# A change to a kernel

A Trainium2 kernel in raw Bass. Each change is traced through the code before it is run; then its result is given, and at the end why.

## The inputs

From the reference program:

~~~python
kernel_name = 'mk_recurrent_d1_jaxref_r8_971093'
_drawn_inputs = setup_inputs
def setup_inputs(seed: int=0):
    np.random.seed(seed)
    _w = jnp.asarray
    def _L0_attn_setup():
        import jax, jax.numpy as jnp
        import numpy as np
        B, C, D, H = (2, 256, 128, 16)
        HE = D // H
        key = jax.random.key(seed)
        k1, k2, k3, k4, k5 = jax.random.split(key, 5)
        s = 0.02
        return {'x': jax.random.normal(k1, (B, C, D), dtype=jnp.float32), 'Wqkv': jax.random.normal(k2, (HE, 3 * HE), dtype=jnp.float32) * s, 'bqkv': jax.random.normal(k3, (3 * HE,), dtype=jnp.float32) * s, 'Wr': jax.random.normal(k4, (D, D), dtype=jnp.float32) * s, 'br': jax.random.normal(k5, (D,), dtype=jnp.float32) * s}
    _L0_attn_in = _L0_attn_setup()
    def _L0_ffn_setup():
        import jax, jax.numpy as jnp
        import numpy as np
        FP8_MAX = 448.0
        key = jax.random.key(seed)
        k_x, k_w, k_b = jax.random.split(key, 3)
        B, S, IN, OUT = (4, 1024, 128, 128)
        x = jax.random.normal(k_x, (B, S, IN), dtype=jnp.float32)
        w_fp32 = jax.random.normal(k_w, (OUT, IN), dtype=jnp.float32)
        weight_fp8 = w_fp32.astype(jnp.float8_e4m3fn).astype(jnp.float32)
        bias = jax.random.normal(k_b, (OUT,), dtype=jnp.float32)
        input_scale = jnp.ones((1,), dtype=jnp.float32)
        weight_scale = jnp.ones((1,), dtype=jnp.float32)
        return {'x': x, 'weight_fp8': weight_fp8, 'bias': bias, 'input_scale': input_scale, 'weight_scale': weight_scale}
    _L0_ffn_in = _L0_ffn_setup()
    _d = {'L0_attn_x': _L0_attn_in['x'], 'L0_attn_Wqkv': _L0_attn_in['Wqkv'], 'L0_attn_bqkv': _L0_attn_in['bqkv'], 'L0_attn_Wr': _L0_attn_in['Wr'], 'L0_attn_br': _L0_attn_in['br'], 'L0_ffn_weight_fp8': _L0_ffn_in['weight_fp8'], 'L0_ffn_bias': _L0_ffn_in['bias'], 'L0_ffn_input_scale': _L0_ffn_in['input_scale'], 'L0_ffn_weight_scale': _L0_ffn_in['weight_scale']}
    _x0 = _d['L0_attn_x']
    _d['L0_attn_x'] = jax.random.normal(jax.random.fold_in(jax.random.key(seed), 1), (4, 1024, 128), dtype=_x0.dtype)
    del _x0
    return _d
def setup_inputs(seed=0):
    import zlib
    import numpy as np
    out = dict(_drawn_inputs(seed))
    spreads = {}
    factors = {'L0_attn_Wqkv': 8.0, 'L0_ffn_bias': 4.136}
    for name, (base, spread) in spreads.items():
        noise = np.random.default_rng([zlib.crc32(name.encode()), seed]).standard_normal(out[name].shape)
        drawn = base * np.exp(spread * noise) if base else spread * noise
        out[name] = jnp.asarray(drawn.astype(out[name].dtype))
    for name, factor in factors.items():
        out[name] = (out[name] * factor).astype(out[name].dtype)
    return out
~~~

## The kernel

This version passes the check below. Parts that the changes do not touch are left out, as marked.

~~~python
from contextlib import ExitStack
import numpy as np
import concourse.bass as bass
from concourse import mybir
F32 = mybir.dt.float32
BF16 = mybir.dt.bfloat16
FP8 = mybir.dt.float8e4
I32 = mybir.dt.int32
ALU = mybir.AluOpType
ACT = mybir.ActivationFunctionType
AX = mybir.AxisListType
P = 128
B, C, D, H = 4, 1024, 128, 16
HE = D // H
TOK = B * C
NBLK = TOK // P
CB = C // P
G = 4
NG = H // G
STEPS = B * NG
PT = 512
PB = PT // P
PIECES = TOK // PT
KEPT = 2 * CB
HELD = KEPT // PB
OPS = 3
NP3 = 3
ROWS = NP3 * NP3 * HE
MROW = 96
VC = HE + 1
VLANE = 16
EARLY = 4 * P + 4
SCALE = float(1.0 / np.sqrt(np.float32(HE)))
EPS = 1e-5
FP8_MAX = 448.0
TWO_ONES = float(np.array([0x3F803F80], np.uint32).view(np.float32)[0])
FINE = 16.0
MEASURED = ((PB, CB), (0, PB), (CB, 2 * CB), (2 * CB, NBLK))
XS = 3
WARM = 20
KEY_ORDER = (0, 3, 6, 7, 4, 5, 1, 2)
DIAG_GAP = (2, 3)
def score_units():
    units = []
    for half in (1, 0):
        blocks, rest = range(half * 4, half * 4 + 4), []
        for i in reversed(blocks):
            nk, first = i % 4, i - i % 4
            if nk:
                per = 2 if i == 1 else 4 // nk
                rest += [(False, i, tuple(range(h, h + per)), first, nk) for h in range(0, G, per)]
        for i in reversed(blocks):
            if i >= 4:
# ... lines 54 to 59 left out
def attend_units():
    units = []
    for half, kbs in ((1, KEY_ORDER), (0, (0, 1, 2, 3))):
        for kb in kbs:
            q0 = max(half * PT, kb * P)
            n = (half + 1) * PT - q0
            per = 2 if half == 0 and n == P else PT // n
            units += [(half, kb, tuple(range(h, h + per)), q0, n) for h in range(0, G, per)]
    return units
def buffer(n, t, slots, units):
    return (units * t + n) % slots
def slot_before(n, t, slots, units):
    return divmod(units * t + n - slots, units)
SU = score_units()
AU = attend_units()
NSU, NAU = len(SU), len(AU)
assert NSU == NAU
NSD = sum(u[0] for u in SU)
NSR = NSU - NSD
HALF1 = max(n for n, u in enumerate(SU) if u[1] >= 4) + 1
HALF1_R = sum(not u[0] for u in SU[:HALF1])
LOWER = min(n for n, u in enumerate(SU) if u[3] < 4)
AHALF1 = sum(u[0] for u in AU)
AKEYS0 = min(n for n, u in enumerate(AU) if u[1] < 4)
PV = [(1, kb) for kb in KEY_ORDER] + [(0, kb) for kb in range(4)]
NPV = len(PV)
NPV1 = sum(half for half, _ in PV)
PV_UNITS = [[n for n, u in enumerate(AU) if (u[0], u[1]) == pv] for pv in PV]
PV_OF = [PV.index((u[0], u[1])) for u in AU]
MASKED = [n for n, (half, kb, _, q0, _) in enumerate(AU) if q0 == kb * P]
NMASK = len(MASKED)
RING = 13
SBANKS, STBANKS = 3, 3
PV_AT = ((10, 15, 17, 19, 19, 22, 30, 33, 37, 42, 42, 42), (7, 10, 17, 17, 24, 24, 30, 30, 37, 40, 42, 43))
SU_AT = (1, 1, 2, 3, 4, 5, 6, 7, 8, 8, 10, 11, 11, 12, 14, 14, 15, 16, 17, 18, 19, 20, 22, 23, 25, 26, 26, 27, 27, 29, 30, 31, 32, 33, 34, 34, 35, 38, 38)
assert all(at > units[-1] for ats in PV_AT for at, units in zip(ats, PV_UNITS))
def first_units():
    units = []
    for half in (1, 0):
        low = 4 * half
        groups = [((low + 1, low, 1), (low + 3, low, 3)), ((low + 2, low, 2),)]
        if half:
            groups += [((i, 0, 4),) for i in (7, 6)]
        groups.append(tuple((i, i, 1) for i in range(low, low + 4)))
        if half:
            groups += [((i, 0, 4),) for i in (5, 4)]
        units += [(half, h, blocks) for blocks in groups for h in range(G)]
    return units
FIRST_BANKS = ((0, 1, 2, 3), (4, 0, 1, 2), (3, 4, 5, 6), (0, 1, 2, 3), (4, 5, 6, 0), (1, 2, 3, 4), (5, 6, 0, 1),
               (2, 0, 1, 6), (2, 0, 1, 6), (2, 0, 1, 6))
def first_bank(n):
    return FIRST_BANKS[n // G][n % G]
FU = first_units()
NFU = len(FU)
FU_DIAG = [n for n, u in enumerate(FU) if u[2][0][0] == u[2][0][1]]
NFR = NFU - len(FU_DIAG)
FHALF1 = sum(u[0] for u in FU)
FHALF1_R = FHALF1 - 4
FKEYS0 = min(n for n, u in enumerate(FU) if u[2][0][1] < 4)
def first_reduced(n):
    return sum(m not in FU_DIAG for m in range(n + 1))
def first_before(bank, n):
    return max([m for m in range(n) if first_bank(m) == bank], default=-1)
def scores_ended(t):
    return 0 if t == 0 else NFU + NSU * (t - 1)
def row_turn(half, t):
    return 2 * t + (0 if half else 1)
def reduced_ended(t):
    return 0 if t == 0 else NFR + NSR * (t - 1)
DIAG_DONE = [n for n, u in enumerate(SU) if u[0]][1::2]
MASK_DELAY = 0
MASK_AFTER = {min(n + MASK_DELAY, (HALF1 if n < HALF1 else NSU) - 1): k for k, n in enumerate(DIAG_DONE)}
DIAG_DELAY = 6
DIAG_AFTER = {min(n + DIAG_DELAY, (HALF1 if n < HALF1 else NSU) - 1): k for k, n in enumerate(DIAG_DONE)}
LAST_FINISH = {35: ['divide', 'times'], 36: ['fill ot'], 37: ['read ot']}
LEFT_FINISH = [('read ot', 1), ('divide', 1), ('store', 0), ('times', 1), ('store', 1), ('read y', 0), ('fill y', 0), ('add', 0), ('read y', 1), ('fill ot', 1), ('fill y', 1), ('add', 1)]
PREPARE = {'norm': 0, 'fill xt': 5, 'read xt': 4, 'scan': 13, 'fill q': 12, 'read q': 12, 'mid q': 15, 'low q': 18, 'fill k': 15, 'read k': 19, 'mid k': 23, 'low k': 23, 'split': 24, 'scale': 65, 'fill v': 41, 'read v': 40, 'fill suf': 54, 'read suf': 54}
FFN = {'halve': 16, 'near': 29, 'far': 41, 'fill ffn': 59, 'read ffn': 58, 'tanh': 61, 'gate': 61}
FINISH = {'divide': 28, 'times': 51, 'fill ot': 65, 'read ot': 65, 'fill y': 68, 'read y': 68, 'add': 68, 'store': 62}
AT = ({'max 0': 3, 'fill out 0': 7, 'read out 0': 7, 'fill rows 0': 10, 'read rows 0': 10, 'v': 14, 'fill rows 1': 32, 'read rows 1': 32, 'fill out 1': 24, 'read out 1': 33, 'weight 0': 13, 'weight 1': 28, 'parts 0': 7, 'parts 1': 25, 'load 1': 5, 'load 0': 34}, {'max 0': 5, 'fill out 0': 5, 'read out 0': 5, 'fill rows 0': 8, 'read rows 0': 10, 'v': 15, 'fill rows 1': 32, 'read rows 1': 32, 'fill out 1': 32, 'read out 1': 30, 'weight 0': 5, 'weight 1': 38, 'parts 0': 3, 'parts 1': 25, 'load 1': 3, 'load 0': 10})
def step_order(parity):
    order, at = [], AT[parity]
    def products(n):
        for back in (1, 0):
            for m in range(NPV):
                if PV_AT[(parity + back) % 2][m] == n + back * NAU:
                    order.append((-back, "PV", m))
                    if m + 1 in (NPV1, NPV):
                        order.append((-back, "SUMS", PV[m][0]))
    for n in range(NAU):
        order.append((0, "AU", n))
        for m in range(NSU):
            if SU_AT[m] == n:
                order.append((1, "SU", m))
                if m == HALF1 - 1:
                    order.append((1, "MAX", 1))
        products(n)
        if n == at["max 0"]:
            order.append((0, "MAX", 0))
        for half in range(2):
            if n == at[f"weight {half}"]:
                order.append((half, "WEIGHT", half))
            if n == at[f"parts {half}"]:
                order.append((half, "PARTS", half))
        for step, what, half in ((0, "rows", 0), (1, "rows", 1), (-1, "out", 0), (0, "out", 1)):
            for kind in ("FILL", "READ"):
                if n == at[f"{kind.lower()} {what} {half}"]:
                    order.append((step, kind, what, half))
        order += [(0, "FFN", stage) for stage, at in FFN.items() if at == n + parity * NAU]
        order += [(0, "PREPARE", stage) for stage, at in PREPARE.items() if at == n + parity * NAU]
        order += [(0, "FINISH", stage) for stage, at in FINISH.items() if at == n + parity * NAU]
        if n == at["v"]:
            order.append((1, "LOADV"))
        for half in range(2):
            if n == at[f"load {half}"]:
                order.append((2, "LOAD", half))
    return order
ORDER = [step_order(0), step_order(1)]
PAIRS = STEPS // 2
LAST = STEPS - 1
AHEAD = PIECES // B
SPLIT = 16 * 2 * NP3
def pieces_for(u):
    return min(u + AHEAD, PIECES) if isinstance(u, int) else u + AHEAD
def later(count, least=1):
    return not isinstance(count, int) or count >= least
def later_than_loop(p):
    return isinstance(p, int) and p >= PIECES - AHEAD
def sums_turn(half, t):
    return t + 1 + (t == LAST and half == 0)
def without(what, of, t):
    return t != LAST and (what == "SUMS" and of[0] == 1 or of[:1] == ["out"] and of[1] == 1)
def rest(n):
    for (stage, p), at in BETWEEN.items():
        if at == n:
            if stage in AHEAD_OF:
                what, *of = AHEAD_OF[stage]
                yield what, 0, 0, of
            else:
                yield "SETUP" if stage in ONCE else "PREPARE", p, None, [stage]
def events(u):
    for par in range(2):
        for step, what, *of in ORDER[par]:
            if what == "AU" and (u, par, of[0]) in MEASURE:
                yield "SETUP", MEASURE[u, par, of[0]], None, ["measure"]
            if what == "AU" and (u, par, of[0]) == STATISTICS:
                yield "SETUP", 3, None, ["statistics"]
            if what in ("PREPARE", "FINISH"):
                p = u + (AHEAD if what == "PREPARE" else -AHEAD)
                if not isinstance(u, int) or 0 <= p < PIECES:
                    yield what, p, None, of
            elif what == "FFN":
                yield what, u, None, of
            else:
                its = u + (par + step) // 2
                if 0 <= its < PAIRS and not without(what, of, 2 * u + par + step):
                    yield what, its, (par + step) % 2, of
            if u == 0 and par == 0 and what == "AU":
                yield from rest(NFU + of[0])
            if u == PAIRS - 1 and par == 1 and what == "AU":
                for stage in LAST_FINISH.get(of[0], ()):
                    yield "FINISH", PIECES - AHEAD, None, [stage]
FIRST = [('PREPARE', 'fill xt', 0), ('SETUP', 'measure', 0), ('SETUP', 'statistics', 0), ('PREPARE', 'read xt', 0), ('PREPARE', 'read a', 0), ('PREPARE', 'norm', 0), ('SETUP', 'measure', 1), ('SETUP', 'v zero', 0), ('PREPARE', 'fill a', 0), ('PREPARE', 'fill b', 0), ('PREPARE', 'read b', 0), ('SETUP', 'statistics', 1), ('PREPARE', 'norm', 1)]
BETWEEN = {('measure', 4): 16, ('mask', 1): 25, ('measure', 5): 29, ('statistics', 2): 30, ('mid q', 1): 7, ('statistics', 3): 37, ('read suf', 1): 55, ('fill v', 1): 43, ('weights', 0): 25, ('mask', 3): 38, ('diag', 0): 27, ('scale', 0): 21, ('load', 0): 14, ('read xt', 1): 2, ('third k', 1): 18, ('read k', 0): 2, ('mid k', 0): 4, ('read v', 1): 43, ('mask', 2): 34, ('spread', 0): 11, ('fill rows', 1): 30, ('parts', 1): 31, ('low k', 0): 7, ('fill a', 1): 4, ('fill v', 0): 37, ('counts', 0): 44, ('max', 1): 28, ('read q', 0): -1, ('others', 1): 50, ('low k', 1): 21, ('others', 0): 31, ('first', 0): -1, ('measure', 3): 6, ('read a', 1): 4, ('read b', 1): 9, ('fill q', 0): -1, ('fill suf', 0): 47, ('scan', 1): 53, ('mid q', 0): -1, ('scan', 0): 39, ('third q', 1): 13, ('read suf', 0): 47, ('fill q', 1): 7, ('first', 1): 10, ('second', 1): 28, ('fill k', 1): 11, ('read v', 0): 40, ('diag', 3): 43, ('fill xt', 1): 3, ('low q', 0): -1, ('diag', 1): 27, ('fill suf', 1): 55, ('scale', 1): 48, ('load', 1): 22, ('measure', 6): 29, ('mid k', 1): 8, ('weight', 1): 45, ('diag', 2): 37, ('low q', 1): 20, ('v', 0): 46, ('read rows', 1): 35, ('read k', 1): 10, ('fill k', 0): 2, ('second', 0): 21, ('mask', 0): 13, ('load', 2): 25, ('load', 3): 36, ('third q', 0): 4, ('measure', 2): 3, ('third k', 0): 10, ('fill b', 1): 4, ('read q', 1): 9}
ONCE = ("measure", "statistics", "weights", "counts", "first", "second", "others", "spread", "load", "mask", "diag")
AHEAD_OF = {"max": ("MAX", 1), "weight": ("WEIGHT", 1), "parts": ("PARTS", 1), "fill rows": ("FILL", "rows", 1),
            "read rows": ("READ", "rows", 1), "v": ("LOADV",)}
MEASURE = {}
STATISTICS = None
def events_ahead():
    for what, stage, p in FIRST:
        yield what, p, None, [stage]
    yield from rest(-1)
    for n in range(NFU):
        yield "FIRST", 0, 0, [n]
        yield from rest(n)
def events_left():
    for step, what, *of in ORDER[0]:
        if step == -1:
            yield what, PAIRS - 1, 1, of
    for stage, which in LEFT_FINISH:
        yield "FINISH", PIECES - AHEAD + which, None, [stage]
def program(nc, x, early, late, out):
    ctx = ExitStack()
    with ctx:
        def sb(name, shape, dt=F32):
            return ctx.enter_context(nc.sbuf_tensor(name, shape, dt))
        def ps(name, shape, dt=F32):
            return ctx.enter_context(nc.psum_tensor(name, shape, dt))
        sems = {}
        def sem(name):
            sems[name] = ctx.enter_context(nc.semaphore(name))
            return sems[name]
        split_dram = nc.dram_tensor("split_dram", (2, H, HE, NP3, NP3, TOK), BF16, kind="Internal").ap()
        x_all = sb("x_all", [P, NBLK, D])
        gate = sb("gate", [P, KEPT, D])
        v_all = sb("v_all", [P, KEPT, H, VC])
        num = sb("num", [P, KEPT, H, VC])
        q_op = sb("q_op", [P, OPS, G, C], BF16)
        k_op = sb("k_op", [P, OPS, G, C], BF16)
        v_op = sb("v_op", [P, 2, CB, G, 48])
        probs = sb("probs", [P, RING, PT])
        diag = sb("diag", [P, 2, 2, G, P])
        ident = sb("ident", [P, P])
        identb = sb("identb", [P, P], BF16)
        w_early = sb("w_early", [P, EARLY])
        w_late = sb("w_late", [P, 6 * P + 2])
        wbd = [w_early[:, 0:P], w_early[:, P:2 * P], w_late[:, 0:P]]
        bqk = w_early[:, 2 * P:2 * P + 2]
        wab = [w_early[:, 2 * P + 2:3 * P + 2], w_early[:, 3 * P + 2:4 * P + 2]]
        bab = w_early[:, 4 * P + 2:4 * P + 4]
        wr_sb, br_sb, bv_wide, wf_raw, bf_sb = (w_late[:, P * n:P * (n + 1)] for n in range(1, 6))
        isc, wsc = w_late[:, 6 * P:6 * P + 1], w_late[:, 6 * P + 1:6 * P + 2]
        by_sb = sb("by_sb", [P, D])
        wf_dq = sb("wf_dq", [P, D])
        wf_t = sb("wf_t", [P, D])
        risc = sb("risc", [P, 1])
        stats = sb("stats", [P, NBLK, 6])
        mean2 = sb("mean2", [P, NBLK])
        mean = sb("mean", [P, NBLK])
# ... lines 280 to 324 left out
        def first_bank_of(kind, p):
            return (st_ps[:, 0, :], st_ps[:, 1, :], st_ps[:, 2, :], pv_ps[:, :])[2 * p + (kind == "b")]
        def xt_bank(p):
            return pv_ps[:, :] if isinstance(p, int) and p == 1 else mix_ps[:, :]
# ... lines 329 to 343 left out
        S = sems
        block = ctx.enter_context(nc.Block())
        def wait_apart(engine, semaphore, value):
            engine.wait_ge(semaphore, value)
            engine.sem_inc(S["waited"], 1)
        def piece_block(p):
            return 8 * (p // 2) + 4 * (1 - p % 2)
        def kept_block(p):
            return 8 * (p % HELD // 2) + 4 * (1 - p % 2)
        def kept_batch(u):
            return CB * (step_batch(u) % 2)
        def piece_carry(p):
            return p + p // 2
        def parts(p):
            if isinstance(p, int) and p == 1:
                return qk_p1[:, :, :, :]
            return qk_p[:, :, :, :]
        def floats(p, side):
            return (y1, y2, z, th)[2 * p + side][:, :, :].rearrange("p n d -> p (n d)")
        def first_scores_bank(n):
            bank = first_bank(n)
            if bank == SBANKS + STBANKS:
                return pv_ps[:, :]
            return s_ps[:, bank, :] if bank < SBANKS else st_ps[:, bank - SBANKS, :]
        def first_rows_bank(h):
            return st_ps[:, h, :] if h < STBANKS else mix_ps[:, :]
        def turned(p):
            return y3[:, :, :].rearrange("p n d -> p (n d)") if isinstance(p, int) and p == 1 else xn_t[:, :]
        def products(engine, stage, p):
            if stage == "times":
                mine = num[:, bass.ds(kept_block(p), PB), :, :]
                if later(p):
                    engine.wait_ge(S["ot_full"], p)
                engine.wait_ge(S["den_inverted"], p + 1)
                engine.tensor_tensor(o_p[:, :, :].rearrange("p n (h e) -> p n h e", e=HE), mine[:, :, :, 0:HE],
                                     rden[:, :, :].rearrange("p n (h a) -> p n h a", a=1)
                                     .to_broadcast([P, PB, H, HE]), ALU.mult).then_inc(S["o_done"], 1)
            elif stage == "add":
                blk = piece_block(p)
                engine.wait_ge(S["y1_done"], p + 1)
                engine.wait_ge(S["gate_done"], p + 1)
                if later(p):
                    engine.wait_ge(S["y3_done"], p)
                engine.tensor_tensor(y2[:, :, :], y1[:, :, :], gate[:, bass.ds(kept_block(p), PB), :], ALU.mult)\
                    .then_inc(S["y2_done"], 1)
                engine.wait_ge(S["y2_done"], p + 1)
                if later(p):
                    engine.wait_ge(S["stored"], 16 * p)
                else:
                    engine.wait_ge(S["v_full"], AHEAD)
                    engine.wait_ge(S["scanned"], AHEAD)
                    engine.wait_ge(S["xs_done"], AHEAD)
                engine.tensor_tensor(y3[:, :, :], y2[:, :, :], x_all[:, bass.ds(blk, PB), :], ALU.add)\
                    .then_inc(S["y3_done"], 1)
        def first_operands(engine, stage, p, done):
            first, end = {"first": (0, 1), "second": (1, 2), "others": (2, NG)}[stage]
            tok, lanes, heads = P * piece_block(p), slice(HE * G * first, HE * G * end), slice(G * first, G * end)
            for c, ready in enumerate(("qk_hi", "qk_mid", "qk_low")):
                for side in range(2):
                    engine.wait_ge(S[ready], 2 * p + side + 1)
                    rows = split_dram[0, heads, :, c, :, bass.ds(tok, PT)] if side == 0 else \
                        split_dram[1, heads, :, :, c, bass.ds(tok, PT)]
                    part = parts(p)[lanes, side, c, :].rearrange("l (n t) -> l n t", n=1)
                    engine.dma_start(rows.rearrange("h f n t -> (h f) n t"),
                                     part.to_broadcast([lanes.stop - lanes.start, NP3, PT])).then_inc(S[done], 16)
        def load_rows(engine, half, t):
            engine.wait_ge(S["rows_copied"], row_turn(half, t))
            engine.dma_start(q_op[MROW:MROW + NP3, t % OPS, :, half * PT:(half + 1) * PT], top_t[:, half, :])\
                .then_inc(S["rows_loaded"], 16)
        def step_batch(u):
            return u // 2
        def step_head(u, par):
            return 8 * (u % 2) + 4 * par
        def run(engine, do):
            def pair(u):
                for event in events(u):
                    do(*event)
            for event in events_ahead():
                do(*event)
            for u in range(PAIRS):
                pair(u)
            for event in events_left():
                do(*event)
        @block.sync
        def _(sp):
            x_v = x
            x_parts = ((PB, CB), (0, PB), (CB, 2 * CB), (2 * CB, 3 * CB), (3 * CB, 4 * CB))
            for n, (first, end) in enumerate(x_parts):
                sp.dma_start(x_all[:, first:end, :], x_v[:, first:end, :]).then_inc(S[f"x_loaded{n}"], 16)
            sp.wait_ge(S["zeros_set"], 2)
            for op in (q_op, k_op):
                for n in range(1, OPS):
                    sp.dma_start(op[64:P, n, :, :], q_op[64:P, 0, :, :]).then_inc(S["zeros_spread"], 16)
            def store_split(p):
                tok = P * piece_block(p)
                for side in range(2):
                    wait_apart(sp, S["qk_low"], 2 * p + side + 1)
                    for c in range(NP3):
                        rows = split_dram[0, :, :, :, c, bass.ds(tok, PT)] if side == 0 else \
                            split_dram[1, :, :, c, :, bass.ds(tok, PT)]
                        sp.dma_start(rows.rearrange("h f c t -> (h f) c t"), parts(p)[:, side, :, :])\
                            .then_inc(S["split_stored"], 16)
            def spread_rows():
                sp.wait_ge(S["rows_set"], 1)
                sp.wait_ge(S["zeros_spread"], 16 * 2 * (OPS - 1))
                for n in range(1, OPS):
                    sp.dma_start(k_op[MROW:MROW + NP3, n, :, :], k_op[MROW:MROW + NP3, 0, :, :])\
                        .then_inc(S["rows_spread"], 16)
            def load_operands(half, u, par):
# ... lines 453 to 457 left out
                if t < NG:
                    stage = ("first", "second", "others", "others")[t]
                    sp.wait_ge(S[f"{stage}_stored0"], SPLIT)
                    if not half:
                        sp.wait_ge(S[f"{stage}_stored1"], SPLIT)
                else:
# ... lines 464 to 469 left out
                for side, op in enumerate((q_op, k_op)):
                    rows = split_dram[side, bass.ds(head, G), :, :, :, bass.ds(tok, PT)]
                    sp.dma_start(op[0:ROWS, t % OPS, :, half * PT:(half + 1) * PT],
                                 rows.rearrange("h f a b t -> (f a b) h t")).then_inc(done, 16)
            out_v = out
            def store_out(p):
                wait_apart(sp, S["y3_done"], p + 1)
                sp.dma_start(out_v[:, bass.ds(piece_block(p), PB), :], y3[:, :, :]).then_inc(S["stored"], 16)
            def do(what, u, par, of):
                if what == "READ" and of[0] == "rows" and (of[1], u, par) != (1, 0, 0):
                    load_rows(sp, of[1], 2 * u + par)
                elif what == "PREPARE" and of[0] == "split" and later(u, AHEAD):
                    store_split(u)
                elif what == "FINISH" and of[0] == "store":
                    store_out(u)
                elif what == "LOAD":
                    load_operands(of[0], u, par)
                elif what == "SETUP" and of[0] in ("first", "others"):
                    first_operands(sp, of[0], u, f"{of[0]}_stored{u}")
                elif what == "SETUP" and of[0] == "spread":
                    spread_rows()
                elif what == "SETUP" and of[0] == "load":
                    load_operands(1 - u % 2, 0, u // 2)
            run(sp, do)
            sp.wait_ge(S["stored"], 16 * PIECES)
        @block.scalar
        def _(act):
            act.dma_start(w_early[:, :], early).then_inc(S["early_loaded"], 16)
            act.dma_start(w_late[:, :], late).then_inc(S["late_loaded"], 16)
            def statistics(c):
                act.wait_ge(S["norm_ready"], c + 1)
                blocks = slice(*MEASURED[c])
                act.activation(std[:, blocks], vareps[:, blocks], ACT.Sqrt).then_inc(S["sqrt_done"], 1)
            def prepare(stage, p):
                if stage == "read xt":
                    act.wait_ge(S["xt_full"], p + 1)
                    if later(p, AHEAD):
# ... lines 507 to 510 left out
                    act.activation(turned(p), xt_bank(p), ACT.Copy).then_inc(S["xt_copied"], 1)
                elif stage in ("read a", "read b"):
                    side = int(stage == "read b")
                    act.wait_ge(S["ab_full"], 2 * p + side + 1)
                    act.wait_ge(S["early_loaded"], 16)
                    act.activation(floats(p, side), first_bank_of("ab"[side], p), ACT.Identity,
                                   bias=bab[:, side:side + 1]).then_inc(S["ab_float"], 1)
                elif stage in ("read q", "read k"):
                    side = int(stage == "read k")
                    act.wait_ge(S["qk_full"], 2 * p + side + 1)
                    act.wait_ge(S["early_loaded"], 16)
                    if later(p, AHEAD):
                        if p == AHEAD:
                            for stage in ("first", "second", "others"):
                                act.wait_ge(S[f"{stage}_stored0"], SPLIT)
                        else:
                            act.wait_ge(S["split_stored"], SPLIT * (p - AHEAD))
                    act.activation(parts(p)[:, side, 0, :], mix_ps[:, :], ACT.Identity,
                                   bias=bqk[:, side:side + 1]).then_inc(S["qk_hi"], 1)
                    if later(p):
                        act.wait_ge(S["qk_res"], 2 * p + side - 1)
                    act.activation(qk_f[:, side, :], mix_ps[:, :], ACT.Identity,
                                   bias=bqk[:, side:side + 1]).then_inc(S["qk_float"], 1)
                elif stage in ("third q", "third k"):
                    side = int(stage == "third k")
                    act.wait_ge(S["qk_res"], 2 * p + side + 1)
                    act.activation(parts(p)[:, side, 1, :], qk_r[:, side, :], ACT.Copy).then_inc(S["qk_mid"], 1)
                elif stage == "scale":
                    if p == 0:
                        act.wait_ge(S["weights_used"], 1)
                    if later(p, XS):
                        act.wait_ge(S["fine_done"], p - XS + 1)
                        act.wait_ge(S["half_done"], p - XS + 1)
                    act.activation(xs[:, p % XS, :], turned(p), ACT.Copy, scale=risc[:, 0:1])\
                        .then_inc(S["xs_done"], 1)
                elif stage == "halve":
                    act.wait_ge(S["xs_done"], p + 1)
                    if later(p):
                        act.wait_ge(S["neg_done"], p)
                    act.activation(xs_half[:, :], xs[:, p % XS, :], ACT.Copy, scale=0.5).then_inc(S["half_done"], 1)
                elif stage == "read v":
                    act.wait_ge(S["v_full"], p + 1)
                    if later(p, HELD):
                        act.wait_ge(S["v_op_ready"], 2 * p - 4)
                    act.activation(v_all[:, bass.ds(kept_block(p), PB), :, 0:HE],
                                   mix_ps[:, :].rearrange("p (n h e) -> p n h e", n=PB, e=HE), ACT.Copy)\
                        .then_inc(S["v_copied"], 1)
                elif stage == "read suf":
                    act.wait_ge(S["suf_full"], p + 1)
                    if later(p, HELD):
# ... lines 561 to 567 left out
                elif stage == "tanh":
                    act.wait_ge(S["z_done"], p + 1)
                    if later(p):
                        act.wait_ge(S["gate_done"], p)
                    act.activation(th[:, :, :], z[:, :, :], ACT.Tanh, scale=0.5).then_inc(S["th_done"], 1)
            def diag_copy(n, t):
                k = sum(v[0] for v in SU[:n])
                act.wait_ge(S["s_full"], scores_ended(t) + n + 1)
                if k >= 4 or later(t):
                    act.wait_ge(S["diag_reduced"], 4 * t + k // 2 - 1)
                act.activation(diag[:, k // 2 % 2, k % 2, :, :],
                               s_ps[:, buffer(n, t, SBANKS, NSU), :].rearrange("p (h k) -> p h k", h=G), ACT.Copy)\
                    .then_inc(S["diag_copied"], 1)
            def first_diag_copy(n):
                k = FU_DIAG.index(n)
                act.wait_ge(S["s_full"], n + 1)
                if k >= 4:
                    act.wait_ge(S["diag_reduced"], k // 2 - 1)
                act.activation(diag[:, k // 2 % 2, k % 2, :, :],
                               first_scores_bank(n).rearrange("p (i k) -> p i k", i=4), ACT.Copy)\
                    .then_inc(S["diag_copied"], 1)
            def weights0(half, par, t):
                act.wait_ge(S["top_ready"], 2 * t + (1 if half else 2))
                act.activation(e0[:, par, half, :, :], top[:, half, :, :], ACT.Exp, scale=-SCALE)\
                    .then_inc(S["e0_ready"], 1)
            def rows_copy(half, t):
                act.wait_ge(S["rows_full"], row_turn(half, t))
                if row_turn(half, t) > 2:
                    act.wait_ge(S["rows_loaded"], 16 * row_turn(half, t - 1))
                act.activation(top_t[:, half, :], mix_ps[0:NP3 * G, :], ACT.Copy)\
                    .then_inc(S["rows_copied"], 1)
            def exps(n, t):
                half, kb, heads, q0, nq = AU[n]
                act.wait_ge(S["st_full"], NAU * t + n + 1)
                before, m = slot_before(n, t, RING, NAU)
                if before >= 0:
                    act.wait_ge(S["pv_done"], NPV * before + PV_OF[m] + 1)
                w = len(heads) * nq
                act.activation(probs[:, buffer(n, t, RING, NAU), 0:w], st_ps[:, buffer(n, t, STBANKS, NAU), 0:w], ACT.Exp, scale=SCALE)\
                    .then_inc(S["exp_done"], 1)
            def copy_sums(half, t):
                turn = sums_turn(half, t)
                act.wait_ge(S["pv_done"], NPV * t + (NPV1 if half else NPV))
                if turn > 2:
                    act.wait_ge(S["sums_full"], turn - 2)
                act.activation(sums_t[:, turn % 2, :], pv_ps[:, :], ACT.Copy).then_inc(S["sums_copied"], 1)
            def finish(stage, p):
                if stage == "read ot":
                    act.wait_ge(S["ot_full"], p + 1)
                    act.activation(o_t[:, :], mix_ps[:, :], ACT.Copy).then_inc(S["ot_copied"], 1)
            def do(what, u, par, of):
                if what == "AU":
                    exps(of[0], 2 * u + par)
                elif what == "SU" and SU[of[0]][0]:
                    diag_copy(of[0], 2 * u + par)
                elif what == "FIRST" and of[0] in FU_DIAG:
                    first_diag_copy(of[0])
                elif what == "WEIGHT":
                    weights0(of[0], par, 2 * u + par)
                elif what == "READ" and of[0] == "rows" and (of[1], u, par) == (1, 0, 0):
                    act.wait_ge(S["zeros_spread"], 16 * 2 * (OPS - 1))
                    for h in range(0, G, 2):
                        act.wait_ge(S["first_rows_full"], h + 1)
                        act.activation(q_op[MROW:MROW + NP3, 0, h, PT:C], first_rows_bank(h)[MROW:MROW + NP3, :], ACT.Copy)\
                            .then_inc(S["first_rows_act"], 1)
                elif what == "READ" and of[0] == "rows":
                    rows_copy(of[1], 2 * u + par)
                elif what == "SETUP" and of[0] == "second":
                    first_operands(act, "second", u, f"second_stored{u}")
                elif what == "SUMS":
                    copy_sums(of[0], 2 * u + par)
                elif what == "SETUP" and of[0] == "statistics":
                    statistics(u)
                elif what == "SETUP" and of[0] == "weights":
                    act.wait_ge(S["late_loaded"], 16)
                    act.activation(wf_dq[:, :], wf_raw, ACT.Copy, scale=wsc).then_inc(S["wf_scaled"], 1)
                    act.wait_ge(S["wf_scaled"], 1)
                    act.activation(wf_t[:, :], wf_dq[:, :], ACT.Copy, scale=isc).then_inc(S["wf_ready"], 1)
                elif what in ("PREPARE", "FFN"):
                    prepare(of[0], u)
                elif what == "FINISH":
# ... lines 649 to 651 left out
        def _(pe):
# ... lines 653 to 658 left out
            def quarters(product, done, bank=mix_ps):
                for i in range(PB):
                    mm = product(bank[:, P * i:P * (i + 1)], i)
                mm.then_inc(S[done], 1)
            def times(w, operand):
                return lambda to, i: pe.matmul(to, operand[:, P * i:P * (i + 1)], w, start=True, stop=True)
            def fill(kind, n, t=None):
                if kind == "xt":
                    pe.wait_ge(S["xn_ready"], PB * n + PB)
                    quarters(lambda to, i: pe.transpose(to, xn[:, i, :], ident[:, :]), "xt_full",
# ... lines 669 to 686 left out
                if kind == "v":
# ... lines 688 to 690 left out
                    return S["v_copied"], n + 1
                if kind == "suf":
                    pe.wait_ge(S["scanned"], n + 1)
                    quarters(times(wbd[2], suf_t), "suf_full")
# ... lines 695 to 705 left out
                if kind == "y":
                    pe.wait_ge(S["ot_copied"], n + 1)
                    quarters(times(wr_sb, o_t), "y_full")
                    return S["y1_done"], n + 1
                if kind == "rows" and (n, t) == (1, 0):
                    pe.wait_ge(S["low_ready"], 1)
                    for h in range(G):
# ... lines 713 to 793 left out
            def values(m, u, par):
# ... lines 795 to 802 left out
                if m == 0 and t == 0:
                    pe.wait_ge(S["s_reduced"], NFR)
                    pe.wait_ge(S["diag_copied"], len(FU_DIAG))
                begins = m == 0 or m == NPV1 and t == LAST
                ends = m + 1 == NPV or m + 1 == NPV1 and t == LAST
# ... lines 808 to 816 left out
            read = [None]
            def refill(kind, n, t=None):
                if n == 0 and kind == "xt":
                    read[0] = fill(kind, n, t)
                    return
                if kind in ("a", "b") or kind == "xt" and n == 1:
                    fill(kind, n, t)
                    return
                if read[0]:
                    pe.wait_ge(*read[0])
                read[0] = fill(kind, n, t)
            def do(what, u, par, of):
# ... lines 829 to 840 left out
                elif what == "SETUP" and of[0] == "weights":
                    pe.wait_ge(*read[0])
                    pe.wait_ge(S["late_loaded"], 16)
                    pe.matmul(mix_ps[:, 0:P], bv_wide, wr_sb, start=True, stop=True).then_inc(S["by_full"], 1)
# ... lines 845 to 847 left out
        def _(dve):
            dve.memset(v_all[:, :, :, HE:VC], 1.0).then_inc(S["setup_dve"], 1)
            dve.memset(carry[:, :], 0.0).then_inc(S["setup_dve"], 1)
            dve.memset(tops[:, :, :, :, :], 0.0).then_inc(S["setup_dve"], 1)
            def measure(c):
                dve.wait_ge(S[f"x_loaded{min(c, 3) if c < 5 else 4}"], 16)
                for n in range(*MEASURED[c]) if c < 3 else range(2 * CB + PB * (c - 3), 2 * CB + PB * (c - 2)):
                    dve.bn_stats(stats[:, n, :], x_all[:, n, :]).then_inc(S["stats_done"], 1)
            def statistics(c):
                first, end = MEASURED[c]
                dve.wait_ge(S["stats_done"], PB if c == 0 else max(end, CB))
                b = slice(first, end)
                dve.tensor_tensor(mean2[:, b], stats[:, b, 1], stats[:, b, 4], ALU.add).then_inc(S["mean_done"], 1)
# ... lines 861 to 863 left out
                dve.wait_ge(S["mean_done"], 6 * c + 3)
                dve.tensor_scalar(mean[:, b], mean2[:, b], 0.5, None, ALU.mult).then_inc(S["mean_done"], 1)
                dve.tensor_tensor(dev2[:, b], dev[:, b], dev[:, b], ALU.mult).then_inc(S["mean_done"], 1)
                dve.wait_ge(S["mean_done"], 6 * c + 5)
# ... lines 868 to 873 left out
                dve.reciprocal(rstd[:, b], std[:, b]).then_inc(S["rstd_ready"], 1)
            def weights():
                dve.wait_ge(S["late_loaded"], 16)
                dve.reciprocal(risc[:, :], isc).then_inc(S["weights_used"], 1)
                dve.wait_ge(S["by_full"], 1)
                dve.tensor_tensor(by_sb[:, :], mix_ps[:, 0:P], br_sb, ALU.add).then_inc(S["wf_ready"], 1)
            def counts():
                dve.wait_ge(S["pool_const"], 4)
                dve.tensor_copy(count[:, :], count_i[:, :]).then_inc(S["count_ready"], 1)
                dve.wait_ge(S["count_ready"], 1)
                for b in range(2):
                    dve.tensor_copy(num[:, CB * b:CB * (b + 1), :, HE],
                                    count[:, :].rearrange("p (n a) -> p n a", a=1).to_broadcast([P, CB, H]))\
                        .then_inc(S["setup_dve"], 1)
# ... lines 888 to 961 left out
            def reduce(n, t):
                is_diag, i, heads, k0, nk = SU[n]
                half = i // 4
                if is_diag:
                    return
                r = n - sum(v[0] for v in SU[:n])
                dve.wait_ge(S["s_full"], scores_ended(t) + n + 1)
                slot = 0 if k0 == 0 else 1
                dve.tensor_reduce(tops[:, half, i % 4, heads[0]:heads[-1] + 1, slot],
                                  s_ps[:, buffer(n, t, SBANKS, NSU), 0:len(heads) * nk * P].rearrange("p (h k) -> p h k", h=len(heads)),
                                  AX.X, ALU.max).then_inc(S["s_reduced"], 1)
            def first_reduce(n):
                half, h, blocks = FU[n]
                if n in FU_DIAG:
                    return
                dve.wait_ge(S["s_full"], n + 1)
                at = 0
                for i, k0, nk in blocks:
                    top_of = dve.tensor_reduce(tops[:, half, i % 4, h:h + 1, 0 if k0 == 0 else 1],
                                               first_scores_bank(n)[:, at:at + nk * P].rearrange("p (h k) -> p h k", h=1),
                                               AX.X, ALU.max)
                    at += nk * P
                top_of.then_inc(S["s_reduced"], 1)
            def first_reduce_diag(k):
                half, h = 1 if k < 2 else 0, 2 * (k % 2)
                dve.wait_ge(S["diag_masked"], k + 1)
                dve.tensor_reduce(tops[:, half, :, h:h + 2, 2].rearrange("p i h -> p h i"),
                                  diag[:, k % 2, :, :, :], AX.X, ALU.max).then_inc(S["diag_reduced"], 1)
            def reduce_diag(k, t):
                half, i = (1, 0) if k < 2 else (0, 0)
                i = 2 * (k % 2)
                dve.wait_ge(S["diag_masked"], 4 * t + k + 1)
                dve.tensor_reduce(tops[:, half, i:i + 2, :, 2],
                                  diag[:, k % 2, :, :, :], AX.X, ALU.max).then_inc(S["diag_reduced"], 1)
            def maxima(half, t):
                n = 2 * t + (1 if half else 2)
                dve.wait_ge(S["s_reduced"], (FHALF1_R if half else NFR) if t == 0 else
                            reduced_ended(t) + (HALF1_R if half else NSR))
                dve.wait_ge(S["diag_reduced"], 4 * t + (2 if half else 4))
                if later(t):
                    dve.wait_ge(S["e0_ready"], n - 2)
                    dve.wait_ge(S["low_ready"], n - 2)
                dve.tensor_reduce(top[:, half, :, :], tops[:, half, :, :, :], AX.X, ALU.max)\
                    .then_inc(S["top_ready"], 1)
# ... lines 1006 to 1060 left out
        def _(pool):
# ... lines 1062 to 1076 left out
            def prepare(stage, p):
                side = int(stage[-1] == "k")
                n = 2 * p + side + 1
                if stage[:-2] == "mid":
# ... lines 1081 to 1085 left out
                    if later(p):
                        pool.wait_ge(S["qk_low"], n - 2)
                    pool.tensor_tensor(qk_r[:, side, :], qk_f[:, side, :], parts(p)[:, side, 0, :], ALU.subtract)                        .then_inc(S["qk_res"], 1)
                elif stage[:-2] == "low":
                    pool.wait_ge(S["qk_mid"], n)
# ... lines 1091 to 1097 left out
            def finish(stage, p):
                if not later_than_loop(p):
                    products(pool, stage, p)
            def mask_diag(k, t):
                wait_apart(pool, S["diag_copied"], NSD * t + 2 * k + 2)
                tile = diag[:, k % 2, :, :, :].rearrange("p i h k -> p (i h) k")
                pool.affine_select(out=tile, in_=tile, compare_op=ALU.is_gt, fill=0.0, base=0,
                                   pattern=[[0, 2 * G], [-1, P]], channel_multiplier=1)\
                    .then_inc(S["diag_masked"], 1)
            def max_parts(half, t):
# ... lines 1108 to 1112 left out
                pool.tensor_scalar(top_n[:, half, :, :], top[:, half, :, :], -1.0, None, ALU.mult)\
                    .then_inc(S["negated"], 1)
                pool.tensor_scalar(hi, top[:, half, :, :], -1.0, None, ALU.mult).then_inc(S["hi_ready"], 1)
                pool.wait_ge(S["negated"], n)
                pool.wait_ge(S["hi_ready"], n)
                pool.tensor_tensor(mid, top_n[:, half, :, :], hi, ALU.subtract).then_inc(S["mid_ready"], 1)
                pool.tensor_tensor(top_r[:, half, :, :], top_n[:, half, :, :], hi, ALU.subtract)\
                    .then_inc(S["res_ready"], 1)
                pool.wait_ge(S["mid_ready"], n)
                pool.wait_ge(S["res_ready"], n)
                pool.tensor_tensor(low, top_r[:, half, :, :], mid, ALU.subtract).then_inc(S["low_ready"], 1)
            def load_v(u, par):
                t = 2 * u + par
                if later(t, 2):
                    pool.wait_ge(S["pv_done"], NPV * (t - 1))
                elif t == 0:
                    pool.wait_ge(S["v_op_zero"], 1)
                    pool.wait_ge(S["setup_dve"], 1)
                pool.wait_ge(S["v_copied"], pieces_for(u))
                pool.tensor_copy(v_op[:, par, :, :, VLANE:VLANE + VC],
                                 v_all[:, bass.ds(kept_batch(u), CB), bass.ds(step_head(u, par), G), :])\
                    .then_inc(S["v_op_ready"], 1)
            def mask_exps(n, t):
                half, kb, heads, q0, nq = AU[n]
                wait_apart(pool, S["exp_done"], NAU * t + n + 1)
                tile = probs[:, buffer(n, t, RING, NAU), 0:len(heads) * nq].rearrange("p (h q) -> p h q", q=nq)[:, :, 0:P]
                pool.affine_select(out=tile, in_=tile, compare_op=ALU.is_gt, fill=0.0, base=0,
                                   pattern=[[0, len(heads)], [1, P]], channel_multiplier=-1)\
                    .then_inc(S["masked"], 1)
# ... lines 1142 to 1157 left out
def kernel(**inputs):
# ... lines 1159 to 1185 left out
    args = [nc.dram_tensor(name, a.shape, mybir.dt.from_np(a.dtype), kind="ExternalInput").ap()
            for name, a in arrays.items()]
    args.append(nc.dram_tensor("out", (P, NBLK, D), F32, kind="ExternalOutput").ap())
# ... lines 1189 to 1192 left out
~~~

## The check

Each version is built for the chip and then run in the instruction-level simulator with its race detector on. The run must end, and the outputs must be finite and agree with the reference within bounds. A version can fail by a data race, a semaphore race, a deadlock, NaN or inf, wrong values, a read of memory that it has not written, or a refusal by the build. The simulator fills memory that was never written with NaN and refuses most reads of bytes that still belong to an earlier tile.

## Change 1, to the kernel above

~~~diff
--- before.py
+++ after.py
@@ -194,10 +194,13 @@
         if at == n:
             if stage in AHEAD_OF:
                 what, *of = AHEAD_OF[stage]
-                yield what, 0, 0, of
+                yield what, 0, 0, of + [p] * (what != "LOADV")
             else:
                 yield "SETUP" if stage in ONCE else "PREPARE", p, None, [stage]
+def placed(what, of, t):
+    return t == 0 and (what in ("MAX", "PARTS", "WEIGHT") and of == [0] or of == ["rows", 0])
 def events(u):
+    held = []
     for par in range(2):
         for step, what, *of in ORDER[par]:
             if what == "AU" and (u, par, of[0]) in MEASURE:
@@ -212,18 +215,30 @@
                 yield what, u, None, of
             else:
                 its = u + (par + step) // 2
-                if 0 <= its < PAIRS and not without(what, of, 2 * u + par + step):
+                if (u, par) == (0, 0) and what == "SU" and held is not None:
+                    held.append((what, its, (par + step) % 2, of))
+                elif 0 <= its < PAIRS and not without(what, of, 2 * u + par + step) \
+                        and not placed(what, of, 2 * u + par + step):
                     yield what, its, (par + step) % 2, of
-            if u == 0 and par == 0 and what == "AU":
+            if (u, par) == (0, 0) and what == "AU":
+                for group in range(len(LOWER_AT)):
+                    if LOWER_AT[group] == of[0]:
+                        for n in range(FHALF1 + G * group, FHALF1 + G * (group + 1)):
+                            yield "FIRST", 0, 0, [n]
                 yield from rest(NFU + of[0])
+                if of[0] == SCORES_FROM:
+                    yield from held
+                    held = None
             if u == PAIRS - 1 and par == 1 and what == "AU":
                 for stage in LAST_FINISH.get(of[0], ()):
                     yield "FINISH", PIECES - AHEAD, None, [stage]
 FIRST = [('PREPARE', 'fill xt', 0), ('SETUP', 'measure', 0), ('SETUP', 'statistics', 0), ('PREPARE', 'read xt', 0), ('PREPARE', 'read a', 0), ('PREPARE', 'norm', 0), ('SETUP', 'measure', 1), ('SETUP', 'v zero', 0), ('PREPARE', 'fill a', 0), ('PREPARE', 'fill b', 0), ('PREPARE', 'read b', 0), ('SETUP', 'statistics', 1), ('PREPARE', 'norm', 1)]
-BETWEEN = {('measure', 4): 16, ('mask', 1): 25, ('measure', 5): 29, ('statistics', 2): 30, ('mid q', 1): 7, ('statistics', 3): 37, ('read suf', 1): 55, ('fill v', 1): 43, ('weights', 0): 25, ('mask', 3): 38, ('diag', 0): 27, ('scale', 0): 21, ('load', 0): 14, ('read xt', 1): 2, ('third k', 1): 18, ('read k', 0): 2, ('mid k', 0): 4, ('read v', 1): 43, ('mask', 2): 34, ('spread', 0): 11, ('fill rows', 1): 30, ('parts', 1): 31, ('low k', 0): 7, ('fill a', 1): 4, ('fill v', 0): 37, ('counts', 0): 44, ('max', 1): 28, ('read q', 0): -1, ('others', 1): 50, ('low k', 1): 21, ('others', 0): 31, ('first', 0): -1, ('measure', 3): 6, ('read a', 1): 4, ('read b', 1): 9, ('fill q', 0): -1, ('fill suf', 0): 47, ('scan', 1): 53, ('mid q', 0): -1, ('scan', 0): 39, ('third q', 1): 13, ('read suf', 0): 47, ('fill q', 1): 7, ('first', 1): 10, ('second', 1): 28, ('fill k', 1): 11, ('read v', 0): 40, ('diag', 3): 43, ('fill xt', 1): 3, ('low q', 0): -1, ('diag', 1): 27, ('fill suf', 1): 55, ('scale', 1): 48, ('load', 1): 22, ('measure', 6): 29, ('mid k', 1): 8, ('weight', 1): 45, ('diag', 2): 37, ('low q', 1): 20, ('v', 0): 46, ('read rows', 1): 35, ('read k', 1): 10, ('fill k', 0): 2, ('second', 0): 21, ('mask', 0): 13, ('load', 2): 25, ('load', 3): 36, ('third q', 0): 4, ('measure', 2): 3, ('third k', 0): 10, ('fill b', 1): 4, ('read q', 1): 9}
+LOWER_AT = (0, 1, 3)
+SCORES_FROM = 6
+BETWEEN = {('measure', 4): 16, ('mask', 1): 25, ('measure', 5): 29, ('statistics', 2): 30, ('mid q', 1): 7, ('statistics', 3): 30, ('read suf', 1): 55, ('fill v', 1): 46, ('weights', 0): 25, ('mask', 3): 43, ('diag', 0): 27, ('scale', 0): 21, ('load', 0): 14, ('read xt', 1): 2, ('third k', 1): 18, ('read k', 0): 2, ('mid k', 0): 4, ('read v', 1): 46, ('mask', 2): 43, ('spread', 0): 11, ('fill rows', 1): 30, ('parts', 1): 31, ('low k', 0): 7, ('fill a', 1): 4, ('fill v', 0): 43, ('counts', 0): 44, ('max', 1): 28, ('read q', 0): -1, ('others', 1): 50, ('low k', 1): 21, ('others', 0): 31, ('first', 0): -1, ('measure', 3): 6, ('read a', 1): 4, ('read b', 1): 9, ('fill q', 0): -1, ('fill suf', 0): 47, ('scan', 1): 53, ('mid q', 0): -1, ('scan', 0): 39, ('third q', 1): 13, ('read suf', 0): 47, ('fill q', 1): 7, ('first', 1): 10, ('second', 1): 28, ('fill k', 1): 11, ('read v', 0): 43, ('diag', 3): 46, ('fill xt', 1): 3, ('low q', 0): -1, ('diag', 1): 27, ('fill suf', 1): 55, ('scale', 1): 48, ('load', 1): 22, ('measure', 6): 29, ('mid k', 1): 8, ('weight', 1): 45, ('diag', 2): 45, ('low q', 1): 20, ('v', 0): 46, ('read rows', 1): 30, ('read k', 1): 10, ('fill k', 0): 2, ('second', 0): 21, ('mask', 0): 13, ('load', 2): 25, ('load', 3): 36, ('third q', 0): 4, ('measure', 2): 3, ('third k', 0): 10, ('fill b', 1): 4, ('read q', 1): 9, ('max', 0): 49, ('parts', 0): 49, ('fill rows', 0): 52, ('read rows', 0): 52, ('weight', 0): 54}
 ONCE = ("measure", "statistics", "weights", "counts", "first", "second", "others", "spread", "load", "mask", "diag")
-AHEAD_OF = {"max": ("MAX", 1), "weight": ("WEIGHT", 1), "parts": ("PARTS", 1), "fill rows": ("FILL", "rows", 1),
-            "read rows": ("READ", "rows", 1), "v": ("LOADV",)}
+AHEAD_OF = {"max": ("MAX",), "weight": ("WEIGHT",), "parts": ("PARTS",), "fill rows": ("FILL", "rows"),
+            "read rows": ("READ", "rows"), "v": ("LOADV",)}
 MEASURE = {}
 STATISTICS = None
 def events_ahead():
@@ -231,7 +246,8 @@
         yield what, p, None, [stage]
     yield from rest(-1)
     for n in range(NFU):
-        yield "FIRST", 0, 0, [n]
+        if n < FHALF1:
+            yield "FIRST", 0, 0, [n]
         yield from rest(n)
 def events_left():
     for step, what, *of in ORDER[0]:
~~~

### Trace

1. The diff, in order.
- `rest`: `AHEAD_OF` stages now carry their half from the key (`of + [p]`), except LOADV.
- `placed`: drops MAX, PARTS, WEIGHT and `["rows", 0]` of half 0 at t=0 from the loop order.
- `events`: at (0,0), SU events go to `held` until AU 6. FIRST units of half 0 are emitted after AU 0, 1 and 3. They touch s_ps banks 0-2, pv_ps, s_full, s_reduced, diag_copied.
- `BETWEEN`: moves statistics 3, fill/read v 0 and 1, mask 2/3, diag 2/3, read rows 1. Adds max, parts, rows and weight of half 0.
- `events_ahead`: emits FIRST only for n < FHALF1.

2. Counts. `first_units` gives half 1 seven groups of four, so FHALF1=28, and half 0 three, so NFU=40. Diagonals are 16-19 and 36-39, so NFR=32 and FHALF1_R=24. AU: half 1 has 4+4+2+1+4+4+4+4=27 units, half 0 has 4+4+2+2=12, so NAU=39. A key of 49 is therefore AU 9.

3. Is every unit emitted once? FIRST 0-27 comes ahead, then `range(28 + 4*group, 32 + 4*group)` after AU 0, 1, 3 gives 28-39. SU_AT starts 1,1,2,3,4,5,6, so SU 0-5 are held. The hook runs right after the yield of AU 6, releases SU 0-5, then sets `held = None`; SU 6, whose SU_AT is 6, follows. They were appended as (SU, 0, 1), so t=1 holds. None is lost or doubled.

4. Are the half-0 events of t=0 emitted once? `placed` matches t=0 with `of == [0]` or `["rows", 0]`. `BETWEEN` supplies max and parts at AU 9, fill and read rows at AU 12, weight at AU 14. ORDER's rows of half 1 has step 1, so t=1, and stays. The half-1 keys yield `[1]` and `["rows", 1]`, matching the test `(of[1], u, par) == (1, 0, 0)`. LOADV gets an empty list, as before.

5. PSUM banks of units 28-39: FIRST_BANKS says (2,0,1,6) three times. Do the attention units cut in? They use st_ps banks n%3, which are first-scores banks 3-5, disjoint. Bank 6 is pv_ps. The PV products start at PV_AT[0][0]=10, and the back=1 ones have its=-1 and are filtered. `values` for m=0, t=0 waits `s_reduced` NFR=32 and `diag_copied` 8. Unit 39 is the eighth diagonal copy, so pv_ps is free.

6. Reuse inside the lower units: bank 2 at 28 follows unit 21, bank 0 at 29 follows 26, bank 1 at 30 follows 27, bank 6 at 31 follows 25. `first_before` names exactly these; the wait is in `first_scores`, which is left out. No other user of these banks now falls between, because SU 0-5 are held past AU 6. The first SU units of t=1 wait in `scores`, also left out; FIRST still precedes SU in tensor-queue order.

7. Semaphore counts. `s_full` rises on the PE in order FIRST 28-39, then SU, so `scores_ended(1)`=40 stays true. `s_reduced`: on the Vector queue the lower reduces come at AU 0 and 1, before any SU reduce. MAX 0 at AU 9 waits for 32; SU reduces may have raised it further, but the first 32 increments are the FIRST ones, and the Trainium skill's PSUM page gives that engine a strict FIFO. `top_ready`: MAX 1 t=0 gives 1, MAX 0 gives 2, MAX 1 of t=1 comes after SU 26 (SU_AT=26) and gives 3. `low_ready` and `e0_ready` (weight 1 at AU 5, weight 0 at AU 14) keep that order.

8. The diag buffer. Units 36, 37 go to slot 0 and wait `diag_reduced` 1; 38, 39 go to slot 1 and wait 2. Those came at key 27. Masks 2 and 3 sit at key 43, after FIRST 36-39, since the LOWER_AT hook precedes `rest`; they need `diag_copied` 6 and 8. Diag 2 and 3 are at AU 5 and 6. `diag_copy` for t=1, k=0 waits 4+0-1=3, so slot 0 is not overwritten early. Diag 3 precedes the held SU within the AU 6 hook, so Vector cannot reach an SU reduce first.

9. MAX 0 needs `diag_reduced` 4, met at AU 6. Parts 0 runs on Pool at AU 9 after masks at AU 3: no cycle. FILL rows at AU 12 on PE needs `low_ready` 2, which needs Pool past mask_exps of units 8 and 9, whose exps PE has long fed. The READ follows on ScalarE, then the SP copy into q_op half 0. Half-0 attention starts at AU 27, after that write.

10. mix_ps order: rows 1 (key 30), v 0 (AU 3), xt 2 (AU 5), v 1 (AU 6), suf 0 (AU 7), rows 0 then q 2 (AU 12, `rest` before PREPARE on every engine). `refill` waits on the preceding reader. Could read xt of p=2, on ScalarE at AU 4, block? It waits `xt_full` 3, from PE after AU 5; AU 5 needs exp 2 for its bank, already issued. PE's fill waits `v_copied` 1, read v 0 at AU 3.

11. xt 2 overwrites xn_t, whose V reader is fill v 0, now AU 3, still earlier. Fill v 1 reads y3. The extra waits of read xt are left out. A wait for `v_full` 2 there would form a cycle, as fill v 1 now waits for `xt_copied`. A parallel `scanned` 2 wait could not have been met in the passing code: scan 1 sits at AU 13, behind exps of the blocked engine. So p=2 is evidently not held to both pieces for the scan; the V wait itself is unseen.

12. LOADV at AU 6 on Pool waits `v_copied` 2. PE fills v 1 after AU 6 and ScalarE reads it at AU 6; neither waits for Pool there. v_op is ready before PV at AU 10.

13. Read rows 1 moves to key 30, beside fill rows 1. ScalarE and possibly Vector wait there for PE, which waits `low_ready` 1 from Pool's parts 1 at key 31. Pool needs `top_ready` 1 from MAX 1 at key 28, already issued by Vector. Pool's earlier mask 1 (25) needs copies issued before 28. Vector's block is finite. Rows 1 leaves st_ps before AU 0; the lower units touch no st bank.

14. Statistics 3 at key 30 follows measure 6 at key 29: `stats_done` 32 is reachable, blocks 16-31 being covered. ScalarE runs its square roots 2 then 3 in the same order, so `sqrt_done` counts match.

15. Weighing. No fault is shown. The riskiest access is pv_ps passing from unit 39 to the first PV product, closed by `pe.wait_ge(S["diag_copied"], len(FU_DIAG))` with `s_reduced` NFR. The residual danger is a cycle through an unseen wait around fill v 1. The forecast is a pass.

Verdict before the run: it passes the check (chance of passing: 80 in 100).

### Result

The version failed with a data race.

~~~text
RaceCondition: Single-core race (core 0)
READ(diag) without proper synchronization with prior op WRITE(diag) which is Pool instruction #29, but this READ is only synchronized with Pool instructions through #28.
Prior Instruction I-10224 :  PL TensorScalarAffineSelect out=[dt.float32@diag_set:[[2048, 128], [1, 1024]]] in=[R[Pool_zero], dt.float32@diag_set:[[2048, 128], [1, 1024]]] base=0 pattern=[[0, 8], [-1, 128]] channel_multiplier=1 compare_op=AluOpType.is_gt fill_value=nan  update:S[diag_masked]++1
Current Instruction I-8487 : DVE TensorReduce wait:S[diag_masked]>=3 out=[dt.float32@tops_set+2:[[96, 128], [3, 2], [12, 4]]] in=[dt.float32@diag_set:[[2048, 128], [128, 8], [1, 128]]] op=AluOpType.max axis=AxisListType.X  update:S[diag_reduced]++1
~~~

## Trying a fix

The read is `first_reduce_diag(2)`: its output `tops_set+2` is half 0, heads 0 and 1, its input is slot 0 of `diag`, and it waits for `diag_masked` 3. The unsynchronized write, Pool #29, is an `affine_select` over slot 0, which is mask 2. `rest` walks `BETWEEN.items()` in the order of the dictionary. The change gives `('mask', 3)` and `('mask', 2)` the same key 43, and mask 3 is written first. Pool therefore masks slot 1 first, which raises the count from 2 to 3 and releases the reduction before mask 2 has finished. Before the change the keys were 38 and 34, so the textual order did not matter. One repair is to emit mask 2 first. Mask 3 is moved behind mask 2 within key 43.

~~~diff
--- before.py
+++ after.py
@@ -237,4 +237,5 @@
 SCORES_FROM = 6
 BETWEEN = {('measure', 4): 16, ('mask', 1): 25, ('measure', 5): 29, ('statistics', 2): 30, ('mid q', 1): 7, ('statistics', 3): 30, ('read suf', 1): 55, ('fill v', 1): 46, ('weights', 0): 25, ('mask', 3): 43, ('diag', 0): 27, ('scale', 0): 21, ('load', 0): 14, ('read xt', 1): 2, ('third k', 1): 18, ('read k', 0): 2, ('mid k', 0): 4, ('read v', 1): 46, ('mask', 2): 43, ('spread', 0): 11, ('fill rows', 1): 30, ('parts', 1): 31, ('low k', 0): 7, ('fill a', 1): 4, ('fill v', 0): 43, ('counts', 0): 44, ('max', 1): 28, ('read q', 0): -1, ('others', 1): 50, ('low k', 1): 21, ('others', 0): 31, ('first', 0): -1, ('measure', 3): 6, ('read a', 1): 4, ('read b', 1): 9, ('fill q', 0): -1, ('fill suf', 0): 47, ('scan', 1): 53, ('mid q', 0): -1, ('scan', 0): 39, ('third q', 1): 13, ('read suf', 0): 47, ('fill q', 1): 7, ('first', 1): 10, ('second', 1): 28, ('fill k', 1): 11, ('read v', 0): 43, ('diag', 3): 46, ('fill xt', 1): 3, ('low q', 0): -1, ('diag', 1): 27, ('fill suf', 1): 55, ('scale', 1): 48, ('load', 1): 22, ('measure', 6): 29, ('mid k', 1): 8, ('weight', 1): 45, ('diag', 2): 45, ('low q', 1): 20, ('v', 0): 46, ('read rows', 1): 30, ('read k', 1): 10, ('fill k', 0): 2, ('second', 0): 21, ('mask', 0): 13, ('load', 2): 25, ('load', 3): 36, ('third q', 0): 4, ('measure', 2): 3, ('third k', 0): 10, ('fill b', 1): 4, ('read q', 1): 9, ('max', 0): 49, ('parts', 0): 49, ('fill rows', 0): 52, ('read rows', 0): 52, ('weight', 0): 54}
+BETWEEN["mask", 3] = BETWEEN.pop(("mask", 3))
 ONCE = ("measure", "statistics", "weights", "counts", "first", "second", "others", "spread", "load", "mask", "diag")
 AHEAD_OF = {"max": ("MAX",), "weight": ("WEIGHT",), "parts": ("PARTS",), "fill rows": ("FILL", "rows"),
~~~

Reinserting the key puts mask 3 last in the dictionary and keeps its value 43. Pool then waits for `diag_copied` 6, masks slot 0, waits for 8 and masks slot 1, so counts 3 and 4 of `diag_masked` name the right slots. No count changes, and other pairs sharing a key, such as diag 0 and 1 or statistics 2 and 3, already stand in order. The remaining risk is an unseen wait around `fill v` 1 or `read xt` that this race hid. A pass is likely. Chance of passing: 80 in 100.

The patched version passed the check.

The pass confirms that the order of the two masks within key 43 was the fault, and that no unseen wait around `fill v` 1 or `read xt` broke the check. The patched version was not run on a chip. The patch cures the fault: it adds no wait, keeps both masks at key 43 and gives up no part of the change. The lines in which Pool turns a `mask` stage into a call are left out; the instruction in the message, with the pattern of `mask_diag` over slot 0, agrees with that reading. The printed ties need no second mend.

## Why change 1 failed

A wait for part of one engine's compute increments identifies a producer only by the order in which the increments are issued, so equal keys in `rest` turn dictionary order into a synchronisation rule. Before the change the distinct keys kept mask 2 first wherever the entries stood.

A chip is exposed too: the Trainium skill's architecture page calls unsynchronised access between engines a real hazard. How far the outputs would move was not run; the maximum appears to serve only as the softmax shift.

The trace in hindsight. Step 8 went wrong. It wrote "Masks 2 and 3 sit at key 43" and "they need `diag_copied` 6 and 8", checked that the copies existed, and took for granted that mask 2 is issued before mask 3. The order of the two entries in the new dictionary was never read, although the loop in `rest` makes it the order of the Pool program. With the wait `k + 1` and the slot `k % 2` in `first_reduce_diag`, the race can be found on paper. Step 15 carried the error on with "No fault is shown", and it looked for the remaining danger in `pv_ps` and `fill v` 1 instead.

Step 10 did consider order within one key on another matter, `rest` before PREPARE, but ties inside `rest` were not examined for the masks. Step 14's tie at key 30 does hold, because `('statistics', 2)` stands before `('statistics', 3)`. The counts in steps 2, 5 and 6 hold: FHALF1 28, NFR 32, and the earlier bank users 21, 26, 27 and 25.

To carry over. When a schedule table is edited so that two stages share a key, read the order in which the generator yields the tie. Then check, for each wait for a count of n, that the first n increments still include the one from the producer of every slot that its reader uses.
